# A change to a kernel

A Trainium2 kernel in raw Bass. Each change is traced through the code before it is run; then its result is given, and at the end why.

## The inputs

The reference program's inputs, by name, type and shape:

~~~text
x: float32 [8, 256, 128]
itok_B_0_7: int32 [8]
itok_B_0_3: int32 [8]
L0_cond_wi: float32 [512, 128]
L0_cond_wo: float32 [128, 512]
L0_cond_common_wi_a: float32 [16, 128]
L0_cond_common_wi_b: float32 [512, 16]
L0_cond_common_wo_a: float32 [16, 512]
L0_cond_common_wo_b: float32 [128, 16]
L0_cond_experts_wi_a: float32 [8, 16, 128]
L0_cond_experts_wi_b: float32 [8, 512, 16]
L0_cond_experts_wo_a: float32 [8, 16, 512]
L0_cond_experts_wo_b: float32 [8, 128, 16]
L0_ffn_Wg: float32 [4, 128, 4]
L0_ffn_bg: float32 [4, 4]
L0_ffn_W1: float32 [4, 128, 512]
L0_ffn_b1: float32 [4, 512]
L0_ffn_W2: float32 [4, 512, 128]
L0_ffn_b2: float32 [4, 128]
L1_cond_lora_A: float32 [4, 16, 128]
L1_cond_lora_B: float32 [4, 128, 16]
L1_cond_lang_embed: float32 [4, 128]
L1_ffn_w1_w: float32 [512, 128]
L1_ffn_w1_s: float32 [512]
L1_ffn_w2_w: float32 [512, 128]
L1_ffn_w2_s: float32 [512]
L1_ffn_h1_w: float32 [512, 512]
L1_ffn_h1_s: float32 [512]
L1_ffn_h2_w: float32 [512, 512]
L1_ffn_h2_s: float32 [512]
L1_ffn_w3_w: float32 [128, 512]
L1_ffn_w3_s: float32 [128]
~~~

## The kernel

This version passes the check below. Parts that the changes do not touch are left out, as marked.

~~~python
from contextlib import ExitStack
import concourse.bass as bass
from concourse import mybir
ACT = mybir.ActivationFunctionType
ALU = mybir.AluOpType
AX_X = mybir.AxisListType.X
F32 = mybir.dt.float32
F32R = mybir.dt.float32r
I32 = mybir.dt.int32
P = 128
BATCHES, SEQ, D = 8, 256, 128
TOKENS = BATCHES * SEQ
CHUNK = 512
CHUNKS = TOKENS // CHUNK
PER_CHUNK = CHUNK // SEQ
F = 512
FC = F // P
RANK = 16
LORA_EXPERTS, LANGS = 8, 4
COND_ALPHA = 2.0
EXPERTS, ROUNDS = 4, 4
# ... lines 22 to 32 stand in the diff
PREP = 3
PREP_AT = (2, 6, 10)
LATE = FFN_PIECES - PREP * (ROUNDS - 1)
MOE_PIECES = 2 * EXPERTS * F // F
V_B1, V_B2, V_S1, V_S2, V_H1, V_H2, V_S3, V_WG = 0, 16, 20, 24, 28, 32, 36, 37
V_N = V_WG + ROUNDS * EXPERTS
MERGES = 2 * BATCHES + 2
# ... lines 40 to 45 left out
GATE_OPS = 14
CONSTS = 5 + EXPERTS
GATE_HALF = 8
# ... lines 49 to 66 left out
def adaln_ffn(nc, x_t, batch_ids, cond_base, lora_all, lang_lora, lang_embed,
              moe_w, vecs, gate_bias, ffn_w, out_t):
    ctx = ExitStack()
    with ctx:
# ... lines 71 to 74 left out
        x0 = sb("x0", [P, CHUNKS, CHUNK], F32)
        cur = sb("cur", [P, CHUNKS, CHUNK], F32)
        xhi = sb("xhi", [P, CHUNKS, CHUNK], F32R)
        xlo = sb("xlo", [P, CHUNKS, CHUNK], F32R)
        moe_hi = sb("moe_hi", [P, 2, EXPERTS * F], F32R)
        moe_lo = sb("moe_lo", [P, 2, EXPERTS * F], F32R)
# ... lines 81 to 83 left out
        lang_lo = sb("lang_lo", [P, BATCHES, D], F32R)
        hid_hi = sb("hid_hi", [P, 2, FC, CHUNK], F32R)
        hid_lo = sb("hid_lo", [P, 2, FC, CHUNK], F32R)
        act_out = sb("act_out", [P, 2, 2, CHUNK], F32)
        cw_all = sb("cw_all", [P, 2, EXPERTS, CHUNK], F32)
        prod = sb("prod", [P, 2, CHUNK], F32)
        stage = sb("stage", [P, RING * F], F32)
# ... lines 91 to 97 left out
        wg = sb("wg", [P, ROUNDS, SQ], F32R)
        wg_now = sb("wg_now", [P, SQ], F32R)
        ids = sb("ids", [1, 2 * BATCHES], I32)
        blank = sb("blank", [P, P], F32)
        upper = sb("upper", [SQ, EXPERTS, EXPERTS], F32)
        need = sb("need", [SQ, EXPERTS], F32)
        turned = sb("turned", [SQ, BLOCKS, SQ], F32)
# ... lines 105 to 117 left out
        tanh_gap = sb("tanh_gap", [SQ, BLOCKS, EXPERTS], F32)
        cw_tok = sb("cw_tok", [SQ, BLOCKS, SQ], F32)
        cw_row = sb("cw_row", [SQ, CHUNK], F32)
# ... lines 121 to 134 stand in the diff
        moe_in = [sem(f"moe_in{i}") for i in range(4)]
        ffn_in = [sem(f"ffn_in{i}") for i in range(2)]
        const_done = sem("const_done")
        x0_hi, x0_split = sem("x0_hi"), sem("x0_split")
        merge_done = sem("merge_done")
        merge_free = sem("merge_free")
        mer_hi_done, mer_lo_done = sem("mer_hi_done"), sem("mer_lo_done")
        moe_hi_done, moe_lo_done = sem("moe_hi_done"), sem("moe_lo_done")
        cond_h_done = sem("cond_h_done")
        relu_hi, relu_lo = sem("relu_hi"), sem("relu_lo")
        cond_cur, cond_xhi = sem("cond_cur"), sem("cond_xhi")
# ... lines 146 to 148 left out
        y_done = sem("y_done")
# ... lines 150 to 152 left out
        xhi_done, xs_done = sem("xhi_done"), sem("xs_done")
        logit_done, gate_step, tanh_done = sem("logit_done"), sem("gate_step"), sem("tanh_done")
        wg_step, wg_done = sem("wg_step"), sem("wg_done")
# ... lines 156 to 160 left out
        evac_done = sem("evac_done")
# ... lines 162 to 164 left out
        low_done = [sem(f"low_done{i}") for i in range(2)]
        out_done = sem("out_done")
# ... lines 167 to 178 stand in the diff
            return (0, 2, 6, 4)[f] if c < CHUNKS - 1 else FC + 2 * (f % 2)
        def out_bank(c):
# ... lines 181 to 196 left out
        def raw_piece(rnd, i, last):
            if last:
                return ffn_raw[:, i, :]
            return ffn_raw[:, bass.ds(PREP * rnd + i, 1), :].rearrange("p i f -> p (i f)")
        def batch_cols(b):
            return slice(SEQ * (b % PER_CHUNK), SEQ * (b % PER_CHUNK) + SEQ)
# ... lines 203 to 221 stand in the diff
                e = sp.value_load(ids[0:1, BATCHES + b:BATCHES + b + 1], min_val=0, max_val=LANGS - 1)
                sp.dma_start(lang_f[b // 4][0:RANK, b % 4, :],
                             lang_lora[bass.ds(e, 1), :, :].rearrange("e r n -> (e r) n")).then_inc(lang_in, 16)
                sp.dma_start(emb[:, b:b + 1],
                             lang_embed[bass.ds(e, 1), :].rearrange("e d -> d e")).then_inc(lang_in, 16)
            def store_gate(slot, turned, read, stored):
                sp.wait_ge(cw_turned, turned)
                if read is not None:
                    sp.wait_ge(cw_ready[slot], read)
# ... lines 231 to 233 left out
                sp.wait_ge(cw_stored, stored)
            def broadcast_gate(slot):
                sp.dma_start(cw_all[:, slot, :, :].rearrange("p e t -> p (e t)"),
# ... lines 237 to 244 stand in the diff
                counts = [(sp.to_reg(2 * pair + slot + 1), sp.to_reg(32 * pair + 16 * slot + 16),
                           sp.to_reg(2 * EXPERTS * pair + EXPERTS * (slot - 1) + ADD0)) for slot in range(2)]
                for slot, (turned, stored, gated) in enumerate(counts):
                    store_gate(slot, turned, read, stored)
                    sp.wait_ge(add_done, gated)
# ... lines 250 to 258 left out
        def _(pool):
            pool.memset(blank[:], 0.0).then_inc(const_done, 1)
            pool.memset(wg_raw[:], 0.0).then_inc(const_done, 1)
            pool.memset(cw_tok[:], 0.0).then_inc(const_done, 1)
            pool.memset(upper[:], 1.0).then_inc(const_done, 1)
            for i in range(EXPERTS):
                pool.memset(need[:, i:i + 1], 2.0 - i).then_inc(const_done, 1)
# ... lines 266 to 292 stand in the diff
                    return
                pool.wait_ge(prod_done, n + 1)
                pool.wait_ge(add_done, ADD0 + n)
                if last and e == 0:
                    pool.tensor_tensor(cur[:, c, :], cur[:, c, :], x0[:, c, :], ALU.add).then_inc(res_done, 1)
                    pool.wait_ge(res_done, c + 1)
                pool.tensor_tensor(cur[:, c, :], cur[:, c, :], prod[:, s % 2, :], ALU.add).then_inc(add_done, 1)
# ... lines 300 to 308 stand in the diff
            pool.wait_ge(ffn_lo_done, LATE)
            pool.dma_start(ffn_raw[:, 0:LATE, :], ffn_w[:, RING:FFN_PIECES, :]).then_inc(ffn_in[1], 16)
# ... lines 311 to 315 left out
            for c in range(CHUNKS):
# ... lines 317 to 321 left out
                if c == 0:
                    pool.wait_ge(xhi_done, CHUNKS * ROUNDS)
                    pool.tensor_tensor(xlo[:, CHUNKS - 1, :], cur[:, CHUNKS - 1, :],
                                       xhi[:, CHUNKS - 1, :].bitcast(F32), ALU.subtract).then_inc(xs_done, 1)
        @block.tensor
        def _(pe):
            def product(out, w_hi, w_lo, r_hi, r_lo, start, stop):
                pe.matmul(out, w_hi, r_hi, start=start, stop=False)
                mm = pe.matmul(out, w_hi, r_lo, start=False, stop=stop and w_lo is None)
# ... lines 331 to 363 stand in the diff
                for f in range(FC):
                    w = slice(f * P, (f + 1) * P)
                    mm = product(bank[:, 2 * (b % 2) + f // 2, (f % 2) * SEQ:(f % 2 + 1) * SEQ],
                                 mer_hi[:, b % AHEAD, 0, w], mer_lo[:, b % AHEAD, 0, w],
                                 xhi[:, b // PER_CHUNK, cols], xlo[:, b // PER_CHUNK, cols], True, True)
# ... lines 369 to 390 stand in the diff
                    pe.wait_ge(xs_done, CHUNKS * rnd + c + 1)
                for f in pieces:
                    if s != 0 or not isinstance(rnd, int) or rnd:
# ... lines 394 to 397 left out
            def expert_out(n, s):
                e = s % EXPERTS
                pe.wait_ge(add_done, n + 1)
                for fc in range(FC):
                    if fc % 2 == 0:
                        pe.wait_ge(lo_done, 2 * n + fc // 2 + 1)
                    w = slice(e * F + fc * D, e * F + (fc + 1) * D)
                    mm = product(bank[:, 4 + s % 2, :], moe_hi[:, 1, w], moe_lo[:, 1, w],
                                 hid_hi[:, s % 2, fc, :], hid_lo[:, s % 2, fc, :], fc == 0, fc == FC - 1)
# ... lines 407 to 415 stand in the diff
                    pe.wait_ge(unit_done, FC * (c - 1) + LAST // 2 + 1)
                for j in range(PER_CHUNK):
                    b, t = PER_CHUNK * c + j, slice(j * SEQ, (j + 1) * SEQ)
                    mm = product(bank[:, project_bank(c), t], lang_hi[:, b, :], lang_lo[:, b, :], xhi[:, c, t], xlo[:, c, t],
                                 True, True)
                mm.then_inc(proj_done, 1)
            def round_steps(rnd, last):
                for s in range(STEPS):
                    n = STEPS * rnd + s
                    if s < STEPS - 1:
# ... lines 426 to 445 stand in the diff
                        pe.wait_ge(low_any_done, 1)
                        pe.reg_load(inexact, low_any[0:1, 0:1].bitcast(I32))
                    expert_out(n, s)
# ... lines 449 to 482 stand in the diff
                round_steps(rnd, False)
            round_steps(ROUNDS - 1, True)
            def gated(c, f, w_lo):
                at = gated_bank(c, f)
# ... lines 487 to 503 left out
            def contract(out, piece, w, t, w_lo):
                for i in range(FC):
# ... lines 506 to 509 left out
                    at, cols = piece(i, w)
                    mm = product(out, ffn_hi[:, at, cols], w_lo and ffn_lo[:, at, cols],
# ... lines 512 to 514 left out
            def wide(kind, c, o, w_lo):
                at = wide_at(kind, c)
# ... lines 517 to 526 left out
                first = 2 + FC * (kind - H1)
# ... lines 528 to 546 left out
                ffn(None)
            with pe.Else():
# ... lines 549 to 570 stand in the diff
                        act.wait_ge(lo_done, 2 * n + f // 2 - 1)
                    act.wait_ge(h_done, FC * n + f + 1)
                    act.activation(act_out[:, f // 2, f % 2, :], bank[:, f, :], ACT.Gelu_apprx_tanh,
                                   bias=vec[:, V_B1 + e * FC + f:V_B1 + e * FC + f + 1]).then_inc(g_done, 1)
                    if f % 2 == 1:
                        if f == 1:
                            act.wait_ge(y_done, Y_COND if first else n + Y_COND - 1)
# ... lines 578 to 583 stand in the diff
                    b, t = PER_CHUNK * c + j, slice(j * SEQ, (j + 1) * SEQ)
                    act.activation(xhi[:, c, t], bank[:, project_bank(c), t], ACT.Identity, bias=emb[:, b:b + 1])\
                       .then_inc(z_hi, 1)
# ... lines 587 to 604 stand in the diff
                        act.activation(weight_piece(ffn_hi, rnd, i), raw_piece(rnd, i, last), ACT.Copy)\
                           .then_inc(ffn_hi_done, 1)
            def relu_high(b):
                act.wait_ge(cond_h_done, b + 1)
                if b >= 2:
                    act.wait_ge(y_done, b - 1)
                act.activation(hid_hi[:, b % 2, 0:2, :], bank[:, 2 * (b % 2):2 * (b % 2) + 2, :], ACT.Relu)\
                   .then_inc(relu_hi, 1)
            def x0_high(c):
                act.wait_ge(x_in[c], 16)
# ... lines 615 to 650 stand in the diff
            with act.Fori(0, ROUNDS - 1) as rnd:
                round_steps(rnd, False)
            round_steps(ROUNDS - 1, True)
            def high(t, pr, done, count):
                if pr == 0 and t < 2:
                    act.wait_ge(y_done, Y_MOE - 1 + t)
# ... lines 657 to 660 left out
            for kind, c in FFN_STAGES:
# ... lines 662 to 684 left out
                elif kind < W3:
                    t, at, v = hidden_at(kind, c), wide_at(kind, c), V_H1 if kind == H1 else V_H2
                    for o in range(FC):
# ... lines 688 to 692 left out
                        if o >= 2 and (kind, c) == LAST_STAGE:
                            act.wait_ge(gelu_done, FC * at + o + 1)
                            act.activation(l1_hi(t)[:, o, :], unsplit(t)[:, o, :], ACT.Copy).then_inc(hi_done, 1)
# ... lines 696 to 698 left out
        def _(dve):
            def x0_low(c):
# ... lines 701 to 729 stand in the diff
                                  .to_broadcast([SQ, BLOCKS, EXPERTS]), ALU.add).then_inc(gate_step, 1)
                dve.wait_ge(gate_step, at + 2)
                dve.tensor_tensor(logit[:], turned[:, :, 0:EXPERTS], logit_lo[:], ALU.add).then_inc(gate_step, 1)
                dve.wait_ge(gate_step, at + 3)
                dve.tensor_tensor(beats[:], logit[:].unsqueeze(3).to_broadcast(shape),
                                  logit[:].unsqueeze(2).to_broadcast(shape), ALU.is_ge).then_inc(gate_step, 1)
                dve.tensor_reduce(top[:], logit[:], AX_X, ALU.max).then_inc(gate_step, 1)
                dve.wait_ge(gate_step, at + 4)
                dve.tensor_tensor(beats_up[:].rearrange("p t i j -> p t (i j)"),
                                  beats[:].rearrange("p t i j -> p t (i j)"),
                                  upper[:].rearrange("p i j -> p (i j)").unsqueeze(1)
                                  .to_broadcast([SQ, BLOCKS, EXPERTS * EXPERTS]), ALU.mult).then_inc(gate_step, 1)
                dve.wait_ge(gate_step, at + 5)
                dve.tensor_tensor(below[:], logit[:], top[:].unsqueeze(2).to_broadcast([SQ, BLOCKS, EXPERTS]),
                                  ALU.subtract).then_inc(gate_step, 1)
                dve.wait_ge(gate_step, at + 6)
                dve.tensor_tensor(net[:], beats_up[:], beats_up[:].rearrange("p t i j -> p t j i"),
                                  ALU.subtract).then_inc(gate_step, 1)
            def gate_choice(q):
                at = GATE_OPS * q + GATE_HALF
                dve.wait_ge(gate_step, at)
                dve.tensor_reduce(wins[:], net[:], AX_X, ALU.add).then_inc(gate_step, 1)
                dve.wait_ge(gate_step, at + 1)
                dve.tensor_tensor(chosen[:], wins[:], need[:].unsqueeze(1).to_broadcast([SQ, BLOCKS, EXPERTS]),
                                  ALU.is_ge).then_inc(gate_step, 1)
                dve.wait_ge(gate_step, at + 2)
                dve.tensor_tensor(below_ch[:], below[:], chosen[:], ALU.mult).then_inc(gate_step, 1)
                dve.tensor_scalar(half_chosen[:], chosen[:], 0.5, None, ALU.mult).then_inc(gate_step, 1)
                dve.wait_ge(gate_step, at + 3)
                dve.tensor_reduce(second[:], below_ch[:], AX_X, ALU.add).then_inc(gate_step, 1)
                dve.wait_ge(gate_step, at + 5)
                dve.scalar_tensor_tensor(half_gap[:], second[:].unsqueeze(2).to_broadcast([SQ, BLOCKS, EXPERTS]),
                                         -0.5, below[:], ALU.mult, ALU.add).then_inc(gate_step, 1)
            def gate_weights(q, first=False):
                dve.wait_ge(tanh_done, q + 1)
                dve.scalar_tensor_tensor(cw_tok[:, :, 0:EXPERTS], tanh_gap[:], 1.0, half_chosen[:],
                                         ALU.add, ALU.mult).then_inc(cw_done, 1)
                dve.wait_ge(cw_done, q + 1)
                if not first:
                    dve.wait_ge(cw_stored, 16 * q)
                dve.transpose(cw_row[:], cw_tok[:].rearrange("p t r -> p (t r)")).then_inc(cw_turned, 1)
# ... lines 771 to 776 left out
            def mixture_sum(rnd, s):
# ... lines 778 to 784 left out
                if e == EXPERTS - 1:
                    dve.wait_ge(prod_done, n + 1)
                    dve.wait_ge(add_done, ADD0 + n)
                    dve.tensor_tensor(cur[:, c, :], cur[:, c, :], prod[:, s % 2, :], ALU.add).then_inc(add_done, 1)
# ... lines 789 to 819 stand in the diff
                        dve.wait_ge(low_max_done, FFN_PIECES)
# ... lines 821 to 845 left out
            def split_gate():
# ... lines 847 to 853 left out
                dve.tensor_tensor(wg[:, :, EXPERTS:2 * EXPERTS], wg_raw[:, :, 0:EXPERTS],
                                  wg[:, :, 0:EXPERTS].bitcast(F32), ALU.subtract).then_inc(wg_step, 1)
                dve.wait_ge(wg_step, 3)
                dve.tensor_copy(wg_now[:], wg[:, 0, :]).then_inc(wg_done, 1)
            def relu_low(b):
                dve.wait_ge(relu_hi, b + 1)
# ... lines 860 to 897 stand in the diff
            def stage_low(t, pr):
# ... lines 899 to 976 left out
~~~

## The check

Each version is built for the chip and then run in the instruction-level simulator with its race detector on. The run must end, and the outputs must be finite and agree with the reference within bounds. A version can fail by a data race, a semaphore race, a deadlock, NaN or inf, wrong values, a read of memory that it has not written, or a refusal by the build. The simulator fills memory that was never written with NaN and refuses most reads of bytes that still belong to an earlier tile. The race detector takes semaphore waits and drains, with what follows from them, as order. Queue order serves between TensorE's matmuls and transposes, except in the row-tile case below; on another engine it does not order a compute instruction's write after an earlier compute instruction's read, whatever the distance. It also counts as data races, when nothing orders them, two engines on one PSUM bank and 32-partition quadrant, reads included; two matmuls from different row tiles of one tiling mode into one bank and quadrant; and two Pool instructions in which different Q7 cores both read or both write the same 16 partitions, the cores being counted from each operand's start partition. A wait on an engine's compute instruction covers its earlier compute instructions. Most reads of SBUF or PSUM bytes last written under another tensor's name are refused, padding included.

## Change 1, to the kernel above

~~~diff
--- before.py
+++ after.py
@@ -22,11 +22,12 @@
 STEPS = CHUNKS * EXPERTS
 SQ = 32
 BLOCKS = CHUNK // SQ
-EARLY = 6
 AHEAD = 4
 LORA_W = D + F + F + D
-LOAD_AFTER = [0, 1, 3, 4]
-MOE_AT = {0: [0], 1: [1], 2: [2], 3: [3], 5: [4, 5], 6: [6, 7]}
+LOAD_AFTER = {3: 1, 5: 2, 7: 3}
+PAIRS = BATCHES // 2
+FIRST_MERGES = 6
+SCRATCH = 6
 FFN_PIECES = 3 + 2 * FC
 WARM, KEEP_WARM = 12, 2
 RING = 9
@@ -121,14 +122,15 @@
         cw_dram = nc.dram_tensor("cw_dram", [2, EXPERTS * CHUNK], F32).ap()
         base = cur[:, CHUNKS - 2:CHUNKS, :]
         lora = stage[:, 0:2 * LORA_W].rearrange("p (h n) -> p h n", h=2)
-        lang_f = [at.rearrange("p h (b n) -> p (h b) n", n=2 * D) for at in (act_out[:, 0, :, :], prod[:])]
+        lang_f = [stage[:, 2 * LORA_W + i * 8 * D:2 * LORA_W + (i + 1) * 8 * D].rearrange("p (b n) -> p b n", n=2 * D)
+                  for i in range(2)]
         mer_hi = ffn_hi[:, 0:2 * AHEAD, :].rearrange("p (b m) f -> p b m f", m=2)
         mer_lo = ffn_lo[:, 0:2 * AHEAD, :].rearrange("p (b m) f -> p b m f", m=2)
         moe_raw = cw_all[:].rearrange("p s e t -> p s (e t)")
         silu = stage[:, 0:FC * CHUNK].rearrange("p (f t) -> p f t", t=CHUNK)
         ffn_raw = stage[:].rearrange("p (i f) -> p i f", f=F)
         bank = ctx.enter_context(nc.psum_tensor("bank", [P, 8, CHUNK], F32))
-        MERGE, GATE, LAST = 6, 7, 3
+        MERGE, GATE, LAST, GATE_FIRST = 6, 7, 3, 5
         x_in = [sem(f"x_in{c}") for c in range(CHUNKS)]
         ids_in, base_in, lang_in, small_in = (sem(n) for n in ("ids_in", "base_in", "lang_in", "small_in"))
         lora_in = [sem(f"lora_in{b}") for b in range(BATCHES)]
@@ -167,12 +169,23 @@
         block = ctx.enter_context(nc.Block())
         def lora_rows(b):
             return slice(32 * (b % 4), 32 * (b % 4) + 2 * RANK)
-        def merged(m):
-            return cur[:, m - 2, :] if m in (2, 3) else act_out[:, 1, m % 2, :]
-        def merge_bank(m):
-            return GATE if m % 2 == 1 and m not in (11, 15) else MERGE
-        def merge_before(m):
-            return max(k for k in range(m) if merge_bank(k) == merge_bank(m))
+        def merge_of(k):
+            return 2 * (k // 4) + k % 2, k % 4 // 2
+        def merge_index(b, kind):
+            return 4 * (b // 2) + 2 * kind + b % 2
+        def merged(k):
+            j = k % SCRATCH
+            return act_out[:, j // 2, j % 2, :] if j < 4 else prod[:, j - 4, :]
+        def merge_bank(k):
+            return (6, 7, 4, 5, 2, 3)[k] if k < FIRST_MERGES else MERGE + k % 2
+        def merge_before(k):
+            return max(i for i in range(k) if merge_bank(i) == merge_bank(k))
+        def moe_pieces(p):
+            return (2 * p, 2 * p + 1)
+        def cond_bank(c):
+            return 5 if c == CHUNKS - 1 else 4
+        def gate_bank(q):
+            return GATE_FIRST if isinstance(q, int) and q == 0 else GATE
         def project_bank(c):
             return LAST if c == CHUNKS - 1 else GATE
         def gated_bank(c, f):
@@ -203,19 +216,17 @@
         @block.sync
         def _(sp):
             sp.dma_start(ids[:], batch_ids).then_inc(ids_in, 16)
-            sp.dma_start(base, cond_base).then_inc(base_in, 16)
             sp.wait_ge(ids_in, 16)
             for b in range(BATCHES):
                 e = sp.value_load(ids[0:1, b:b + 1], min_val=0, max_val=LORA_EXPERTS - 1)
                 sp.dma_start(lora[lora_rows(b), b // 4, :],
                              lora_all[bass.ds(e, 1), :, :].rearrange("e r n -> (e r) n")).then_inc(lora_in[b], 16)
                 if b in LOAD_AFTER:
-                    c = LOAD_AFTER.index(b)
+                    c = LOAD_AFTER[b]
                     sp.dma_start(x0[:, c, :], x_t[:, c * CHUNK:(c + 1) * CHUNK]).then_inc(x_in[c], 16)
-                if b == 2:
-                    for i in range(4):
-                        half = slice((i % 2) * 2 * F, (i % 2 + 1) * 2 * F)
-                        sp.dma_start(moe_raw[:, i // 2, half], moe_w[:, i // 2, half]).then_inc(moe_in[i], 16)
+            for i in range(4):
+                half = slice((i % 2) * 2 * F, (i % 2 + 1) * 2 * F)
+                sp.dma_start(moe_raw[:, i // 2, half], moe_w[:, i // 2, half]).then_inc(moe_in[i], 16)
             sp.dma_start(vec[:], vecs).then_inc(small_in, 16)
             sp.dma_start(gbias[:], gate_bias.to_broadcast([SQ, ROUNDS * EXPERTS])).then_inc(small_in, 16)
             for b in range(BATCHES):
@@ -237,8 +248,7 @@
                              cw_dram[slot:slot + 1, :].to_broadcast([P, EXPERTS * CHUNK])).then_inc(cw_ready[slot], 16)
             for slot in range(2):
                 store_gate(slot, slot + 1, None, 16 * slot + 16)
-            sp.wait_ge(moe_lo_done, MOE_PIECES)
-            for slot in range(2):
+                sp.wait_ge(moe_lo_done, MOE_PIECES)
                 broadcast_gate(slot)
             with sp.Fori(1, ROUNDS * CHUNKS // 2) as pair:
                 read = sp.to_reg(16 * pair)
@@ -266,27 +276,24 @@
             pool.wait_ge(const_done, 4)
             pool.affine_select(out=upper[:], in_=upper[:], compare_op=ALU.is_gt, fill=0.0, base=0,
                                pattern=[[-1, EXPERTS], [1, EXPERTS]], channel_multiplier=0).then_inc(const_done, 1)
-            def conditioned_low(c):
-                pool.wait_ge(cond_cur, c + 1)
-                pool.wait_ge(cond_xhi, c + 1)
-                pool.tensor_tensor(xlo[:, c, :], cur[:, c, :], xhi[:, c, :].bitcast(F32), ALU.subtract)\
-                    .then_inc(xs_done, 1)
-            for b in range(-1, BATCHES):
-                for m in range(2 * b + 5 if b >= 0 else 0, min(2 * b + 7, 2 * BATCHES)):
-                    pool.wait_ge(mer_hi_done, m + 1)
-                    pool.tensor_tensor(mer_lo[:, m // 2 % AHEAD, m % 2, :], merged(m),
-                                       mer_hi[:, m // 2 % AHEAD, m % 2, :].bitcast(F32), ALU.subtract)\
-                        .then_inc(mer_lo_done, 1)
-                    if m == 2 * b + 5 and b % 2 == 0 and b >= 2:
-                        conditioned_low(b // 2 - 1)
-                if b == 6:
-                    conditioned_low(CHUNKS - 2)
-                for i in MOE_AT.get(b, ()):
-                    piece = slice((i % EXPERTS) * F, (i % EXPERTS + 1) * F)
-                    pool.wait_ge(moe_hi_done, i + 1)
-                    pool.tensor_tensor(moe_lo[:, i // EXPERTS, piece], moe_raw[:, i // EXPERTS, piece],
-                                       moe_hi[:, i // EXPERTS, piece].bitcast(F32), ALU.subtract)\
-                        .then_inc(moe_lo_done, 1)
+            def merged_low(k):
+                b, kind = merge_of(k)
+                pool.wait_ge(mer_hi_done, k + 1)
+                pool.tensor_tensor(mer_lo[:, b % AHEAD, kind, :], merged(k),
+                                   mer_hi[:, b % AHEAD, kind, :].bitcast(F32), ALU.subtract).then_inc(mer_lo_done, 1)
+            def moe_low(i):
+                piece = slice((i % EXPERTS) * F, (i % EXPERTS + 1) * F)
+                pool.wait_ge(moe_hi_done, i + 1)
+                pool.tensor_tensor(moe_lo[:, i // EXPERTS, piece], moe_raw[:, i // EXPERTS, piece],
+                                   moe_hi[:, i // EXPERTS, piece].bitcast(F32), ALU.subtract)\
+                    .then_inc(moe_lo_done, 1)
+            for k in range(FIRST_MERGES):
+                merged_low(k)
+            for p in range(PAIRS):
+                for half, i in enumerate(moe_pieces(p)):
+                    for k in range(4 * p + 2 * half + 6, min(4 * p + 2 * half + 8, 2 * BATCHES)):
+                        merged_low(k)
+                    moe_low(i)
             def mixture_add(rnd, s, last):
                 n, c, e = STEPS * rnd + s, s // EXPERTS, s % EXPERTS
                 if e == EXPERTS - 1:
@@ -300,9 +307,8 @@
             pool.wait_ge(merge_done, MERGES)
             pool.dma_start(ffn_raw, ffn_w[:, 0:RING, :]).then_inc(ffn_in[0], 16)
             for i in range(2):
-                pool.wait_ge(cond_xhi, CHUNKS - 1 + i)
+                pool.wait_ge(xs_done, CHUNKS - 1 + i)
                 pool.memset(prod[:, i, :], 0.0).then_inc(add_done, 1)
-            conditioned_low(CHUNKS - 1)
             with pool.Fori(0, ROUNDS - 1) as rnd:
                 for s in range(STEPS):
                     mixture_add(rnd, s, False)
@@ -331,33 +337,37 @@
                 if w_lo is None:
                     return mm
                 return pe.matmul(out, w_lo, r_hi, start=False, stop=stop)
-            def merge(m):
-                if m >= 2:
-                    pe.wait_ge(merge_free, merge_before(m) + 1)
-                if m in (13, 17):
-                    pe.wait_ge(gate_step, GATE_OPS * (m // 4 - 3) + 1)
-                if m >= 2 * BATCHES:
-                    pe.wait_ge(lang_in, 32 * BATCHES)
-                    for j in range(4):
-                        factors = lang_f[m - 2 * BATCHES][0:RANK, j, :]
-                        mm = pe.matmul(bank[:, merge_bank(m), j * D:(j + 1) * D], factors[:, 0:D], factors[:, D:2 * D],
-                                       start=True, stop=True)
-                    mm.then_inc(merge_done, 1)
-                    return
-                b, rows, half = m // 2, lora_rows(m // 2), m // 2 // 4
+            def merge_pair(k):
+                b, kind = merge_of(k)
+                if k >= FIRST_MERGES:
+                    pe.wait_ge(merge_free, merge_before(k + 1) + 1)
                 pe.wait_ge(lora_in[b], 16)
-                if m % 2 == 0:
-                    pe.matmul(bank[:, merge_bank(m), :], lora[rows, half, 0:D], lora[rows, half, D:D + F],
-                              start=True, stop=True).then_inc(merge_done, 1)
-                else:
-                    for fc in range(FC):
-                        a = D + F + fc * P
-                        mm = pe.matmul(bank[:, merge_bank(m), fc * D:(fc + 1) * D], lora[rows, half, a:a + P],
-                                       lora[rows, half, D + 2 * F:LORA_W], start=True, stop=True)
-                    mm.then_inc(merge_done, 1)
+                pe.wait_ge(lora_in[b + 1], 16)
+                for fc in range(FC if kind else 1):
+                    for i in range(2):
+                        rows, half = lora_rows(b + i), b // 4
+                        if kind == 0:
+                            mm = pe.matmul(bank[:, merge_bank(k + i), :], lora[rows, half, 0:D], lora[rows, half, D:D + F],
+                                           start=True, stop=True)
+                        else:
+                            a = D + F + fc * P
+                            mm = pe.matmul(bank[:, merge_bank(k + i), fc * D:(fc + 1) * D], lora[rows, half, a:a + P],
+                                           lora[rows, half, D + 2 * F:LORA_W], start=True, stop=True)
+                        if fc == (FC - 1 if kind else 0):
+                            mm.then_inc(merge_done, 1)
+            def merge_lang(k):
+                pe.wait_ge(merge_free, merge_before(k) + 1)
+                pe.wait_ge(lang_in, 32 * BATCHES)
+                for j in range(4):
+                    factors = lang_f[k - 2 * BATCHES][0:RANK, j, :]
+                    mm = pe.matmul(bank[:, merge_bank(k), j * D:(j + 1) * D], factors[:, 0:D], factors[:, D:2 * D],
+                                   start=True, stop=True)
+                mm.then_inc(merge_done, 1)
             def cond_hidden(b):
-                pe.wait_ge(mer_lo_done, 2 * b + 1)
+                pe.wait_ge(mer_lo_done, merge_index(b, 0) + 1)
                 pe.wait_ge(x0_split, b // PER_CHUNK + 1)
+                if b == 1:
+                    pe.wait_ge(merge_free, FIRST_MERGES)
                 if b >= 2:
                     pe.wait_ge(relu_lo, b - 1)
                 cols = batch_cols(b)
@@ -369,22 +379,24 @@
                 mm.then_inc(cond_h_done, 1)
             def cond_out(b):
                 c = b // PER_CHUNK
-                pe.wait_ge(mer_lo_done, 2 * b + 2)
+                pe.wait_ge(mer_lo_done, merge_index(b, 1) + 1)
                 pe.wait_ge(relu_lo, b + 1)
-                if c >= 2 and b % PER_CHUNK == 0:
-                    pe.wait_ge(cond_xhi, c - 1)
+                if c >= 1 and b % PER_CHUNK == 0:
+                    pe.wait_ge(xs_done, c)
+                    if c == CHUNKS - 1:
+                        pe.wait_ge(gate_step, 1)
                 for fc in range(FC):
                     w = slice(fc * D, (fc + 1) * D)
                     r = slice((fc % 2) * SEQ, (fc % 2 + 1) * SEQ)
-                    mm = product(bank[:, 4 + c % 2, batch_cols(b)], mer_hi[:, b % AHEAD, 1, w], mer_lo[:, b % AHEAD, 1, w],
+                    mm = product(bank[:, cond_bank(c), batch_cols(b)], mer_hi[:, b % AHEAD, 1, w], mer_lo[:, b % AHEAD, 1, w],
                                  hid_hi[:, b % 2, fc // 2, r], hid_lo[:, b % 2, fc // 2, r], fc == 0, fc == FC - 1)
                 mm.then_inc(y_done, 1)
             def warm(count):
                 for i in range(count):
-                    pe.matmul(bank[:, 4, 0:P], blank[:], blank[:], start=True, stop=True)
-            def logits(c):
-                pe.matmul(bank[0:SQ, GATE, :], wg_now[:], xhi[:, c, :], start=True, stop=False)
-                pe.matmul(bank[0:SQ, GATE, :], wg_now[:], xlo[:, c, :], start=False, stop=True).then_inc(logit_done, 1)
+                    pe.matmul(bank[:, 0, 0:P], blank[:], blank[:], start=True, stop=True)
+            def logits(c, at):
+                pe.matmul(bank[0:SQ, at, :], wg_now[:], xhi[:, c, :], start=True, stop=False)
+                pe.matmul(bank[0:SQ, at, :], wg_now[:], xlo[:, c, :], start=False, stop=True).then_inc(logit_done, 1)
             def expert_in(n, s, rnd, pieces=range(FC)):
                 c, e = s // EXPERTS, s % EXPERTS
                 if e == 0:
@@ -407,9 +419,10 @@
                 mm.then_inc(y_done, 1)
             def project(c):
                 pe.wait_ge(xs_done, CHUNKS * ROUNDS + c + 1)
-                if c == 0:
-                    pe.wait_ge(gate_step, GATE_OPS * (CHUNKS * ROUNDS - 1) + 1)
-                    pe.wait_ge(merge_free, MERGES)
+                if c < 2:
+                    pe.wait_ge(gate_step, GATE_OPS * (CHUNKS * ROUNDS - 2 + c) + 1)
+                    if c == 0:
+                        pe.wait_ge(merge_free, MERGES)
                 elif c < CHUNKS - 1:
                     pe.wait_ge(evac_done, 2 * c)
                 else:
@@ -426,20 +439,18 @@
                         expert_in(n + 1, s + 1, rnd)
                     elif not last:
                         expert_in(n + 1, 0, rnd + 1)
-                    c = s // EXPERTS - 1
-                    if s == 1:
-                        pe.wait_ge(xs_done, CHUNKS * rnd + CHUNKS)
-                        pe.wait_ge(gate_step, GATE_OPS * (CHUNKS * rnd + CHUNKS - 2) + 1)
-                        logits(CHUNKS - 1)
-                    elif s % EXPERTS == 1:
-                        if last:
-                            project(c)
-                        else:
-                            if c == 0:
+                    if s % EXPERTS == EXPERTS - 1:
+                        k = s // EXPERTS + 2
+                        if not (last and k >= CHUNKS):
+                            if k == CHUNKS:
                                 pe.wait_ge(wg_done, rnd + 2)
-                            pe.wait_ge(xs_done, CHUNKS * (rnd + 1) + c + 1)
-                            pe.wait_ge(gate_step, GATE_OPS * (CHUNKS * (rnd + 1) + c - 1) + 1)
-                            logits(c)
+                            pe.wait_ge(xs_done, CHUNKS * (rnd + k // CHUNKS) + k % CHUNKS + 1)
+                            pe.wait_ge(gate_step, GATE_OPS * (CHUNKS * rnd + k - 1) + 1)
+                            if last and k == CHUNKS - 1:
+                                pe.wait_ge(evac_done, 2)
+                            logits(k % CHUNKS, GATE)
+                    elif last and s % EXPERTS == 1 and s > 1:
+                        project(s // EXPERTS - 1)
                     if last and s == STEPS - 1:
                         return
                     if last and s == STEPS - 2:
@@ -449,34 +460,31 @@
             inexact = pe.alloc_register("inexact")
             pe.wait_ge(const_done, 1)
             warm(WARM)
-            for m in range(4):
-                merge(m)
-                if m >= 1:
-                    warm(KEEP_WARM)
-            cond_hidden(0)
-            for m in range(4, EARLY):
-                merge(m)
-            for b in range(BATCHES):
-                c = b // 2 - 1
-                if b + 1 < BATCHES:
-                    cond_hidden(b + 1)
-                if 2 * b + 6 < MERGES:
-                    merge(2 * b + 6)
-                if b == BATCHES - 1:
+            for k in range(0, FIRST_MERGES, 2):
+                merge_pair(k)
+                warm(KEEP_WARM)
+            for p in range(PAIRS):
+                cond_hidden(2 * p)
+                cond_hidden(2 * p + 1)
+                if p < PAIRS - 1:
+                    merge_pair(4 * p + 6)
+                if p == 1:
+                    pe.wait_ge(wg_done, 1)
+                    pe.wait_ge(xs_done, 1)
+                    logits(0, GATE_FIRST)
+                if p == PAIRS - 1:
                     pe.wait_ge(moe_lo_done, 1)
-                    pe.wait_ge(relu_lo, b)
+                    pe.wait_ge(relu_lo, BATCHES - 1)
                     expert_in(0, 0, 0, range(0, 2))
-                cond_out(b)
-                if 2 * b + 7 < MERGES:
-                    merge(2 * b + 7)
-                if b % 2 == 0 and c >= 0:
-                    pe.wait_ge(merge_free, 4 * c + 10)
-                    if c == 0:
-                        pe.wait_ge(wg_done, 1)
-                    else:
-                        pe.wait_ge(gate_step, GATE_OPS * (c - 1) + 1)
-                    pe.wait_ge(xs_done, c + 1)
-                    logits(c)
+                cond_out(2 * p)
+                cond_out(2 * p + 1)
+                if p < PAIRS - 2:
+                    merge_pair(4 * p + 8)
+                elif p == PAIRS - 2:
+                    for k in range(2 * BATCHES, MERGES):
+                        merge_lang(k)
+            pe.wait_ge(merge_free, MERGES)
+            logits(1, GATE)
             expert_in(0, 0, 0, range(2, FC))
             pe.wait_ge(moe_lo_done, MOE_PIECES)
             with pe.Fori(0, ROUNDS - 1) as rnd:
@@ -549,22 +557,22 @@
                 ffn(True)
         @block.scalar
         def _(act):
-            def merged_high(m):
-                if m >= 2 * BATCHES:
-                    act.wait_ge(merge_done, m + 1)
-                    half = m - 2 * BATCHES
+            def merged_high(k):
+                if k >= 2 * BATCHES:
+                    act.wait_ge(merge_done, k + 1)
+                    half = k - 2 * BATCHES
                     act.activation(lang_hi[:, 4 * half:4 * half + 4, :].rearrange("p b d -> p (b d)"),
-                                   bank[:, merge_bank(m), :], ACT.Copy).then_inc(mer_hi_done, 1)
+                                   bank[:, merge_bank(k), :], ACT.Copy).then_inc(mer_hi_done, 1)
                     return
-                b = m // 2
-                act.wait_ge(merge_free, m + 1)
+                b, kind = merge_of(k)
+                act.wait_ge(merge_free, k + 1)
                 if b >= AHEAD:
-                    act.wait_ge(cond_h_done if m % 2 == 0 else y_done, b - AHEAD + 1)
-                act.activation(mer_hi[:, b % AHEAD, m % 2, :], merged(m), ACT.Copy).then_inc(mer_hi_done, 1)
+                    act.wait_ge(cond_h_done if kind == 0 else y_done, b - AHEAD + 1)
+                act.activation(mer_hi[:, b % AHEAD, kind, :], merged(k), ACT.Copy).then_inc(mer_hi_done, 1)
             def tanh_gate(q):
                 act.wait_ge(gate_step, GATE_OPS * q + GATE_OPS)
                 act.activation(tanh_gap[:], half_gap[:], ACT.Tanh).then_inc(tanh_done, 1)
-            def hidden(n, s, first=False):
+            def hidden(n, s, first=False, gate=None):
                 e = s % EXPERTS
                 for f in range(FC):
                     if f % 2 == 0 and not first:
@@ -578,6 +586,8 @@
                         act.wait_ge(g_done, FC * n + f + 1)
                         act.activation(hid_hi[:, s % 2, f - 1:f + 1, :], act_out[:, f // 2, :, :], ACT.Copy)\
                            .then_inc(hi_done, 1)
+                    if f == 1 and gate is not None:
+                        tanh_gate(gate)
             def project_high(c):
                 act.wait_ge(proj_done, c + 1)
                 for j in range(PER_CHUNK):
@@ -587,18 +597,14 @@
             def round_steps(rnd, last):
                 for s in range(STEPS):
                     n = STEPS * rnd + s
+                    c = s // EXPERTS
+                    gate = CHUNKS * rnd + c + 1 if s % EXPERTS == 1 and not (last and c == CHUNKS - 1) else None
                     if s < STEPS - 1:
-                        hidden(n + 1, s + 1)
+                        hidden(n + 1, s + 1, gate=gate)
                     elif not last:
                         hidden(n + 1, 0)
-                    c = s // EXPERTS - 1
-                    if s <= EXPERTS:
-                        if s % EXPERTS == 0:
-                            tanh_gate(CHUNKS * rnd + CHUNKS - 2 + s // EXPERTS)
-                    elif s % EXPERTS == 0 and not last:
-                        tanh_gate(CHUNKS * (rnd + 1) + s // EXPERTS - 2)
-                    elif s % EXPERTS == 1 and last:
-                        project_high(c)
+                    if last and s % EXPERTS == 1 and s > 1:
+                        project_high(c - 1)
                     if s in PREP_AT[:LATE if last else PREP]:
                         i = PREP_AT.index(s)
                         act.wait_ge(ffn_in[1 if last else 0], 16)
@@ -615,36 +621,37 @@
                 act.activation(xhi[:, c, :], x0[:, c, :], ACT.Copy).then_inc(x0_hi, 1)
             def conditioned(c):
                 act.wait_ge(y_done, PER_CHUNK * (c + 1))
+                act.activation(xhi[:, c, :], bank[:, cond_bank(c), :], ACT.Copy).then_inc(cond_xhi, 1)
                 if c >= CHUNKS - 2:
                     act.wait_ge(merge_free, 2 * BATCHES)
-                act.activation(cur[:, c, :], bank[:, 4 + c % 2, :], ACT.Copy).then_inc(cond_cur, 1)
-                act.activation(xhi[:, c, :], bank[:, 4 + c % 2, :], ACT.Copy).then_inc(cond_xhi, 1)
+                act.activation(cur[:, c, :], bank[:, cond_bank(c), :], ACT.Copy).then_inc(cond_cur, 1)
+            def moe_high(i):
+                piece = slice((i % EXPERTS) * F, (i % EXPERTS + 1) * F)
+                act.wait_ge(moe_in[i // 2], 16)
+                act.activation(moe_hi[:, i // EXPERTS, piece], moe_raw[:, i // EXPERTS, piece], ACT.Copy)\
+                   .then_inc(moe_hi_done, 1)
+            act.dma_start(x0[:, 0, :], x_t[:, 0:CHUNK]).then_inc(x_in[0], 16)
+            act.dma_start(base, cond_base).then_inc(base_in, 16)
             act.wait_ge(const_done, 1)
             act.activation(low_any[0:1, :], blank[0:1, 0:1], ACT.Gelu_apprx_tanh)
-            for m in range(4):
-                merged_high(m)
-            x0_high(1)
-            relu_high(0)
-            merged_high(4)
-            for b in range(BATCHES):
-                c = b // 2 - 1
-                if b % 2 == 0 and c >= 0:
-                    conditioned(c)
-                if 2 * b + 5 < MERGES:
-                    merged_high(2 * b + 5)
-                if b % 2 == 0 and b >= 2 and c + 2 < CHUNKS:
-                    x0_high(c + 2)
-                if b + 1 < BATCHES:
-                    relu_high(b + 1)
-                if 2 * b + 6 < MERGES:
-                    merged_high(2 * b + 6)
-                for i in MOE_AT.get(b, ()):
-                    piece = slice((i % EXPERTS) * F, (i % EXPERTS + 1) * F)
-                    act.wait_ge(moe_in[i // 2], 16)
-                    act.activation(moe_hi[:, i // EXPERTS, piece], moe_raw[:, i // EXPERTS, piece], ACT.Copy)\
-                       .then_inc(moe_hi_done, 1)
-                if b % 2 == 1 and c >= 1:
-                    tanh_gate(c - 1)
+            x0_high(0)
+            for k in range(FIRST_MERGES):
+                merged_high(k)
+                if k == 3:
+                    x0_high(1)
+            for p in range(PAIRS):
+                relu_high(2 * p)
+                relu_high(2 * p + 1)
+                for half, i in enumerate(moe_pieces(p)):
+                    for k in range(4 * p + 2 * half + 6, min(4 * p + 2 * half + 8, MERGES)):
+                        merged_high(k)
+                    moe_high(i)
+                    if half == 0 and p + 2 < CHUNKS:
+                        x0_high(p + 2)
+                if p == 2:
+                    tanh_gate(0)
+                if p < CHUNKS - 1:
+                    conditioned(p)
             act.wait_ge(mer_lo_done, 2 * BATCHES)
             hidden(0, 0, True)
             conditioned(CHUNKS - 1)
@@ -701,29 +708,33 @@
                 dve.wait_ge(x0_hi, c + 1)
                 dve.tensor_tensor(xlo[:, c, :], x0[:, c, :], xhi[:, c, :].bitcast(F32), ALU.subtract)\
                    .then_inc(x0_split, 1)
-            def merged_sum(m):
-                if m >= 2 * BATCHES:
-                    half = m - 2 * BATCHES
-                    dve.wait_ge(mer_hi_done, m + 1)
+            def merged_sum(k):
+                if k >= 2 * BATCHES:
+                    half = k - 2 * BATCHES
+                    dve.wait_ge(mer_hi_done, k + 1)
                     pick = slice(4 * half, 4 * half + 4)
-                    dve.tensor_tensor(lang_lo[:, pick, :].rearrange("p b d -> p (b d)"), bank[:, merge_bank(m), :],
+                    dve.tensor_tensor(lang_lo[:, pick, :].rearrange("p b d -> p (b d)"), bank[:, merge_bank(k), :],
                                       lang_hi[:, pick, :].rearrange("p b d -> p (b d)").bitcast(F32),
                                       ALU.subtract).then_inc(merge_free, 1)
                     return
-                b = m // 2
-                if m == 0:
+                if k == 0:
                     dve.wait_ge(base_in, 16)
-                dve.wait_ge(merge_done, m + 1)
-                if m >= 4:
-                    dve.wait_ge(mer_lo_done, m - 1 if m >= EARLY else m - 3)
-                dve.scalar_tensor_tensor(merged(m), bank[:, merge_bank(m), :], COND_ALPHA, base[:, m % 2, :],
+                dve.wait_ge(merge_done, k + 1)
+                if k >= SCRATCH:
+                    dve.wait_ge(mer_lo_done, k - SCRATCH + 1)
+                dve.scalar_tensor_tensor(merged(k), bank[:, merge_bank(k), :], COND_ALPHA, base[:, merge_of(k)[1], :],
                                          ALU.mult, ALU.add).then_inc(merge_free, 1)
+            def conditioned_low(c):
+                dve.wait_ge(cond_xhi, c + 1)
+                dve.tensor_tensor(xlo[:, c, :], bank[:, cond_bank(c), :], xhi[:, c, :].bitcast(F32), ALU.subtract)\
+                   .then_inc(xs_done, 1)
             def gate_order(c, rnd):
                 q = CHUNKS * rnd + c
                 at = GATE_OPS * q
+                logit_at = gate_bank(q)
                 shape = [SQ, BLOCKS, EXPERTS, EXPERTS]
                 dve.wait_ge(logit_done, q + 1)
-                dve.transpose(turned[:].rearrange("p t r -> p (t r)"), bank[0:SQ, GATE, :]).then_inc(gate_step, 1)
+                dve.transpose(turned[:].rearrange("p t r -> p (t r)"), bank[0:SQ, logit_at, :]).then_inc(gate_step, 1)
                 dve.wait_ge(gate_step, at + 1)
                 dve.tensor_tensor(logit_lo[:], turned[:, :, EXPERTS:2 * EXPERTS],
                                   gbias[:, bass.ds(EXPERTS * rnd, EXPERTS)].unsqueeze(1)
@@ -789,31 +800,25 @@
             def round_steps(rnd, last):
                 for s in range(STEPS):
                     n, c, e = STEPS * rnd + s, s // EXPERTS, s % EXPERTS
-                    if s <= EXPERTS + 1:
-                        if e == 1:
-                            gate_weights(CHUNKS * rnd + CHUNKS - 2 + c)
-                    elif e == 1 and not last:
-                        gate_weights(CHUNKS * (rnd + 1) + c - 2)
                     if s < STEPS - 1:
                         hidden_low(n + 1, s + 1)
                     elif not last:
                         hidden_low(n + 1, 0)
+                    gated = not (last and c == CHUNKS - 1)
+                    if e == 1 and gated:
+                        gate_weights(CHUNKS * rnd + c + 1)
                     if last and e == 1 and c >= 1:
                         project_low(c - 1)
                     if last and s == STEPS - 1:
                         return
                     mixture_sum(rnd, s)
-                    if s == 1:
-                        gate_order(CHUNKS - 1, rnd)
-                    elif s == 2:
-                        gate_choice(CHUNKS * rnd + CHUNKS - 1)
-                        if not last:
-                            dve.tensor_copy(wg_now[:], wg[:, bass.ds(rnd + 1, 1), :].rearrange("p r e -> p (r e)"))\
-                               .then_inc(wg_done, 1)
-                    elif e == 1 and not last:
-                        gate_order(c - 1, rnd + 1)
-                    elif e == 2 and not last:
-                        gate_choice(CHUNKS * (rnd + 1) + c - 1)
+                    if e == 0 and gated:
+                        gate_choice(CHUNKS * rnd + c + 1)
+                    elif e == EXPERTS - 1 and not (last and c >= CHUNKS - 2):
+                        gate_order((c + 2) % CHUNKS, rnd + (c + 2) // CHUNKS)
+                    if s == 2 * EXPERTS and not last:
+                        dve.tensor_copy(wg_now[:], wg[:, bass.ds(rnd + 1, 1), :].rearrange("p r e -> p (r e)"))\
+                           .then_inc(wg_done, 1)
                     if s in PREP_AT[:LATE if last else PREP]:
                         weight_low(rnd, PREP_AT.index(s), last)
                     if last and s == PREP_AT[LATE - 1] + 1:
@@ -860,38 +865,34 @@
                 dve.scalar_tensor_tensor(hid_lo[:, b % 2, 0:2, :], bank[:, 2 * (b % 2):2 * (b % 2) + 2, :], 0.0,
                                          hid_hi[:, b % 2, 0:2, :].bitcast(F32), ALU.max, ALU.subtract)\
                    .then_inc(relu_lo, 1)
-            for m in range(4):
-                merged_sum(m)
-                if m == 1:
-                    dve.wait_ge(x_in[0], 16)
-                    dve.tensor_copy(xhi[:, 0, :], x0[:, 0, :]).then_inc(x0_hi, 1)
-                    x0_low(0)
-            x0_low(1)
-            merged_sum(4)
-            relu_low(0)
-            for b in range(BATCHES):
-                c = b // 2 - 1
-                if 2 * b + 5 < MERGES:
-                    merged_sum(2 * b + 5)
-                if b % 2 == 0 and c >= 0:
-                    if c + 2 < CHUNKS:
-                        x0_low(c + 2)
-                elif c >= 0:
-                    if c == 0:
-                        dve.wait_ge(const_done, CONSTS)
-                    gate_order(c, 0)
-                if 2 * b + 6 < MERGES:
-                    merged_sum(2 * b + 6)
-                if b + 1 < BATCHES:
-                    relu_low(b + 1)
-                if b == 1:
+            x0_low(0)
+            for k in range(FIRST_MERGES):
+                merged_sum(k)
+                if k == 3:
+                    x0_low(1)
+            for p in range(PAIRS):
+                relu_low(2 * p)
+                relu_low(2 * p + 1)
+                for k in range(4 * p + 6, min(4 * p + 8, MERGES)):
+                    merged_sum(k)
+                if p + 2 < CHUNKS:
+                    x0_low(p + 2)
+                if p == 0:
                     split_gate()
-                if b % 2 == 0 and c >= 1:
-                    gate_choice(c - 1)
-                elif c >= 1:
-                    gate_weights(c - 1, c == 1)
+                if p == 1:
+                    dve.wait_ge(const_done, CONSTS)
+                    gate_order(0, 0)
+                if p == 2:
+                    gate_choice(0)
+                if p == 3:
+                    gate_weights(0, True)
+                for k in range(4 * p + 8, min(4 * p + 10, MERGES)):
+                    merged_sum(k)
+                if p < CHUNKS - 1:
+                    conditioned_low(p)
+            gate_order(1, 0)
+            conditioned_low(CHUNKS - 1)
             hidden_low(0, 0)
-            gate_choice(CHUNKS - 2)
             with dve.Fori(0, ROUNDS - 1) as rnd:
                 round_steps(rnd, False)
             round_steps(ROUNDS - 1, True)
~~~

### Trace

1. Hunks in order:
- Constants: `EARLY` and `MOE_AT` go; `LOAD_AFTER` becomes a dict; `PAIRS` = 4, `FIRST_MERGES` = 6 and `SCRATCH` = 6 arrive.
- `lang_f` moves into `stage`; `GATE_FIRST` = 5.
- Helpers: merge numbering, scratch slots, merge banks, `cond_bank` (4, or 5 for the last chunk), `gate_bank`.
- sync: DMA order, two loads moved to ACT, a gate broadcast per slot.
- Pool: `merged_low`, `moe_low`; `conditioned_low` is gone; the memsets wait on `xs_done`.
- PE: `merge_pair`, `merge_lang`, `cond_hidden`, `cond_out`, warm bank 0, logits with a bank argument, new project waits, new round schedule, new prologue.
- ACT: `merged_high`, `hidden` with a gate, `conditioned` reordered, `moe_high`, new prologue.
- DVE: `merged_sum`, `conditioned_low` now reading PSUM, `gate_order` bank, schedule, prologue.

2. Space for `lang_f`. `LORA_W` = 128+512+512+128 = 1280, so lora takes columns 0 to 2559 of `stage`. The two pieces take 2560 to 3583 and 3584 to 4607. `RING * F` = 4608, so it fits exactly. The overwrite by `pool.dma_start(ffn_raw, ...)` waits for `merge_done` at `MERGES` = 18, after every lora and lang matmul.

3. Merge numbering. `merge_of` gives k=0,1 → (0,0),(1,0); k=2,3 → (0,1),(1,1); k=4 → (2,0); k=15 → (7,1). `merge_index(7,1)` = 12+2+1 = 15, so the two agree.

4. Do the interleaved row tiles in `merge_pair` meet in one bank? For k=0 the rows are 0:32 into bank 6 and 32:64 into bank 7; k=2 uses 4 and 5, and k=4 uses 2 and 3. Within a pair the banks differ. For k=6, `merge_before(7)` = 1, so the wait is `merge_free` ≥ 2, covering banks 6 and 7. For k=14 the wait is 14, after sums 12 and 13. `merge_lang(16)` waits for 15 and `merge_lang(17)` for 16. Each reuse follows the reader's increment, which follows the old matmul.

5. Reuse of banks 2 to 5. `cond_hidden(0)` writes banks 0 and 1. `cond_hidden(1)` writes 2 and 3 after `pe.wait_ge(merge_free, FIRST_MERGES)`. `cond_out(0)` writes bank 4 after `mer_lo_done` ≥ 3, which follows merged_sum(2)'s read. `logits(0, GATE_FIRST)` writes bank 5 after the wait for 6. `cond_out(6)` writes bank 5 after `gate_step` ≥ 1, the transpose that reads the logits.

6. The scratch. `merged(6)` reuses `act_out[:,0,0]` after `mer_lo_done` ≥ 1, which follows ACT's and Pool's reads of k=0. Pool's `memset` of `prod` waits for `xs_done` ≥ 3; that follows `cond_xhi` 3, `y_done` 6, and `cond_out(5)`'s wait `mer_lo_done` ≥ 12, hence reads 10 and 11. Pool's own write after read is thereby ordered through semaphores.

7. Now `conditioned` on ACT. Its two instructions both read `bank[:, cond_bank(c), :]`: first into `xhi` with `.then_inc(cond_xhi, 1)`, then into `cur` with `.then_inc(cond_cur, 1)`. DVE's new `conditioned_low` has `dve.wait_ge(cond_xhi, c + 1)` and then reads `bank[:, cond_bank(c), :]` too. Question: is the second ACT read ordered with the DVE read?

8. Take c=0 at p=0. ACT issues the xhi copy from bank 4 (cond_xhi = 1), then the cur copy from bank 4 with no wait between, since `if c >= CHUNKS - 2` is false. DVE runs as soon as `cond_xhi` ≥ 1. The wait covers ACT's xhi copy and earlier work, not the later cur copy. No printed DVE wait names `cond_cur`, and the ACT cur copy does not wait for `xs_done`. Before its conditioned_low(0), DVE's other waits are for merge, relu and split work; none follows ACT's cur copy, which is the last ACT instruction of p=0. So the two reads of bank 4, all four quadrants, are unordered.

9. Does read against read count? The Trainium skill's PSUM page says any two engines on one bank and quadrant collide, ScalarE read with VectorE read included, and the check counts reads too. In the earlier version Pool subtracted from `cur` in SBUF, and both bank reads were on ACT alone, so this pairing is new.

10. Other chunks. c=1 has the same form. At c=2 ACT additionally waits for `merge_free` ≥ 16; DVE has run merged_sum(15) at p=2 before its conditioned_low(2), so that wait gives no order after the DVE read. c=3 repeats it in bank 5. The overlap is also likely in time: both start right after the xhi copy.

11. Could a deadlock come before it? At p=0, PE does `cond_hidden(0)`, `cond_hidden(1)`, `merge_pair(6)`, `cond_out(0)`, `cond_out(1)`, `merge_pair(8)`. merge_pair(8) waits for `merge_free` ≥ 8, from DVE's sums 6 and 7, which precede its sums 8 and 9. Sum 8 waits for `mer_lo_done` ≥ 3. DVE then reaches `conditioned_low(0)`; `y_done` ≥ 2 needs only `cond_out(1)`, whose `mer_lo_done` ≥ 4 and `relu_lo` ≥ 2 are met. At p=1, `logits(0)` needs `xs_done` ≥ 1 and `wg_done` ≥ 1, both from DVE at p=0. `gate_order(0,0)` at p=1 comes after sums 10 and 11, which need only `merge_pair(10)`, issued before the logits. No cycle appears up to the race. At p=2, `merge_lang` needs sums 14 and 15, which DVE runs before sum 16.

12. Later overwrite of bank 4: `cond_out(2)` waits for `xs_done` ≥ 1 and for `relu_lo` ≥ 3. The latter follows relu_high(2), which is after conditioned(0) on ACT, so the cur copy is covered there. `expert_out` likewise follows `lo_done`, after `hidden` on ACT. The PE writes are therefore ordered; only the ACT and DVE reads are not.

13. Rounds, briefly. `gate_weights` at e=1 follows `tanh_gate` with q = CHUNKS*rnd+c+1 on ACT, issued within `hidden(n+1)` at f=1, and the DVE `gate_choice` of that q ran one step earlier. `project(1)` still has a `gate_step` wait of 14*15+1 for bank 7. Some of the evacuation lines are left out.

14. Weighing. Merge banks, scratch and prologue order close by semaphores. The unordered reads of bank 4 by ACT's cur copy and DVE's `conditioned_low(0)` are certain on every schedule for the race detector, and come early in the run. The forecast is a data race, a PSUM bank conflict.

Verdict before the run: it fails with a data race (chance of passing: 4 in 100).

### Result

The version failed with a data race.

~~~text
PsumBankConflict: PSUM bank conflict (core 0): DVE READ(bank) and the earlier Activation READ(bank) both use PSUM bank 4, partitions 0-31, and nothing orders them: the earlier instruction is Activation instruction #22 and engine DVE is only synchronized with Activation instructions through #21.
Prior Instruction I-3495 : ACT Activation out=[dt.float32@cur_set:[[2048, 128], [1, 512]]] in=[dt.float32@bank_set+2048:[[4096, 128], [1, 512]], 0, 1, 0] func=ActivationFunctionType.Copy  update:S[cond_cur]++1
Current Instruction I-4637 : DVE TensorTensor wait:S[cond_xhi]>=1 out=[dt.float32r@xlo_set:[[2048, 128], [1, 512]]] in=[dt.float32@bank_set+2048:[[4096, 128], [1, 512]], dt.float32@xhi_set:[[2048, 128], [1, 512]]] op=AluOpType.subtract  update:S[xs_done]++1
Prior Instruction Traceback:
  File 
~~~

## Trying a fix

Step 8 found this: ACT's `cond_cur` copy is Activation #22, and `cond_xhi` covers DVE only through #21, so both read bank 4. Making `conditioned_low` wait for `cond_cur` orders both reads, on bank 5 too, and keeps DVE's PSUM subtraction.

~~~diff
--- before.py
+++ after.py
@@ -726,5 +726,5 @@
                                          ALU.mult, ALU.add).then_inc(merge_free, 1)
             def conditioned_low(c):
-                dve.wait_ge(cond_xhi, c + 1)
+                dve.wait_ge(cond_cur, c + 1)
                 dve.tensor_tensor(xlo[:, c, :], bank[:, cond_bank(c), :], xhi[:, c, :].bitcast(F32), ALU.subtract)\
                    .then_inc(xs_done, 1)
~~~

The `cond_cur` wait covers the earlier xhi copy as well, for all four chunks, and `xs_done` then also follows the write of `cur` that later mixture additions use. For chunks 2 and 3 the copy needs `merge_free` 16, which DVE reaches before `conditioned_low(2)`, so no cycle appears. No space or count changes. The remaining risk is a hidden race in the new round schedule or in left-out lines. Chance of passing: 83 in 100.

The patched version passed the check.

The run confirms the cure within the check: no further fault showed, the hidden race feared did not appear, and the patched version was not run on a chip. The wait orders real accesses. It gives up the overlap of DVE's subtraction with ACT's `cur` copy, which the new xhi-first order allowed. Holding the `cur` copy for `xs_done` instead would also order the two reads; that was not tried.

## Why change 1 failed

The deciding rule is that two engines may not be in one PSUM bank and 32-partition quadrant unordered, reads included; the check and the Trainium skill's PSUM page state it. Before the change Pool subtracted from `cur` in SBUF after waits on both semaphores, and both bank reads were ACT's own. By that page a chip is harmed when such reads overlap in time: the collision error is raised and colliding reads mostly return wrong data. This kernel on a chip: not run.

The trace in hindsight. Steps 7 and 8 decided it, and the message confirms them. Step 13 has one false word: "`project(1)` still has a `gate_step` wait of 14*15+1". The number is right, since `CHUNKS * ROUNDS - 2 + c` is 15 for c = 1, but before the change only c == 0 had that wait, and c = 1 used `evac_done`. The patched version, which differs by one wait, settles the doubts on merge banks, scratch and deadlock for the simulator. Step 11's "need only `merge_pair(10)`" leaves out that sums 10 and 11 also wait for `mer_lo_done` at 5 and 6; Pool's first six merges supply those, so the finding of no cycle stands.

To carry over. When an instruction's operand moves to a PSUM bank that another engine also uses, check that each access by that engine to the same bank and quadrant, reads included, is ordered before or after the instruction. A wait on the access that produced the other operand does not cover a later one.
